# A change to a kernel

A Trainium2 kernel in raw Bass. Each change is traced through the code before it is run; then its result is given, and at the end why.

## The inputs

From the reference program:

~~~python
kernel_name = 'mk_adaln_ffn_d1_seqx_r4_5651e8'
_drawn_inputs = setup_inputs
def setup_inputs(seed: int=0):
    np.random.seed(seed)
    _w = jnp.asarray
    def _rec_inputs():
        import jax
        import jax.numpy as jnp
        _rk = jax.random.key(seed)
        x = 7.22e-05 + 1 * jax.random.normal(jax.random.fold_in(_rk, 1), (8, 512, 256), jnp.float32)
        _lenS = 512 - jax.random.randint(jax.random.fold_in(_rk, 7), (8,), 0, max(1, 512 // 4) + 1, jnp.int32)
        _lenS2 = 512 - jax.random.randint(jax.random.fold_in(_rk, 8), (8,), 0, max(1, 512 // 4) + 1, jnp.int32)
        cond_2048 = 0.997298 + 0.498944 * jax.random.normal(jax.random.fold_in(_rk, 11), (8, 512), jnp.float32)
        return (x, cond_2048)
    x, cond_2048 = _rec_inputs()
    def _L0_cond_setup():
        import jax, jax.numpy as jnp
        import numpy as np
        EPS_IN = 1e-05
        EPS_DM = 1e-08
        def _dcoef(weight, style):
            return jax.lax.rsqrt(jnp.einsum('oi,bi->bo', jnp.square(weight), jnp.square(style)) + EPS_DM)
        key = jax.random.key(seed)
        ks = jax.random.split(key, 7)
        B, S, H = (8, 256, 256)
        lim = 1.0 / np.sqrt(H)
        u = lambda k, shp: jax.random.uniform(k, shp, jnp.float32, -lim, lim)
        return {'x': jax.random.normal(ks[0], (B, S, H), jnp.float32), 'q_weight': u(ks[1], (H, H)), 'k_weight': u(ks[2], (H, H)), 'v_weight': u(ks[3], (H, H)), 'w_weight': u(ks[4], (H, H)), 'u_weight': u(ks[5], (H, H)), 'styles': jax.random.normal(ks[6], (B, 2 * H), jnp.float32) * 0.5 + 1.0, 'num_heads': 16}
    _L0_cond_all = _L0_cond_setup()
    _L0_cond_in = {k: v for k, v in _L0_cond_all.items() if k in ('q_weight', 'k_weight', 'v_weight', 'w_weight', 'u_weight')}
    del _L0_cond_all
    def _L0_ffn_setup():
        import jax, jax.numpy as jnp
        import numpy as np
        INT8_MAX = 127.0
        def _absmax_scale(x, axes):
            amax = jnp.max(jnp.abs(x), axis=axes, keepdims=True)
            return jnp.maximum(amax, 1e-12) / INT8_MAX
        key = jax.random.key(seed)
        k1, k2 = jax.random.split(key)
        lhs = jax.random.normal(k1, (4, 2048, 256), dtype=jnp.float32)
        rhs = jax.random.normal(k2, (256, 256), dtype=jnp.float32)
        return {'lhs': lhs, 'rhs': rhs}
    _L0_ffn_all = _L0_ffn_setup()
    _L0_ffn_in = {k: v for k, v in _L0_ffn_all.items() if k in ('rhs',)}
    del _L0_ffn_all
    return {'x': x, 'cond_2048': cond_2048, 'L0_cond_q_weight': _L0_cond_in['q_weight'], 'L0_cond_k_weight': _L0_cond_in['k_weight'], 'L0_cond_v_weight': _L0_cond_in['v_weight'], 'L0_cond_w_weight': _L0_cond_in['w_weight'], 'L0_cond_u_weight': _L0_cond_in['u_weight'], 'L0_ffn_rhs': _L0_ffn_in['rhs']}
def setup_inputs(seed=0):
    import zlib
    import numpy as np
    out = dict(_drawn_inputs(seed))
    spreads = {}
    factors = {}
    for name, (base, spread) in spreads.items():
        noise = np.random.default_rng([zlib.crc32(name.encode()), seed]).standard_normal(out[name].shape)
        drawn = base * np.exp(spread * noise) if base else spread * noise
        out[name] = jnp.asarray(drawn.astype(out[name].dtype))
    for name, factor in factors.items():
        out[name] = (out[name] * factor).astype(out[name].dtype)
    return out
~~~

## The kernel

This version passes the check below. Parts that the changes do not touch are left out, as marked.

~~~python
from contextlib import ExitStack
import concourse.bass as bass
from concourse import mybir
F32 = mybir.dt.float32
F32R = mybir.dt.float32r
BF16 = mybir.dt.bfloat16
I32 = mybir.dt.int32
ALU = mybir.AluOpType
ACT = mybir.ActivationFunctionType
AX = mybir.AxisListType
P = 128
INT8_MAX = 127.0
MAGIC = 1.5 * 2.0 ** 23
EPS_NORM, EPS_DEMOD, EPS_AMAX = 1e-5, 1e-8, 1e-12
SAFE_SCORE = 60.0
Q_PARTS = (0, 0, 1)
K_PARTS = (0, 1, 0)
PART_PRODUCTS = ((0, 0), (0, 1), (1, 0))
WQ, WK, WV, WW, WU = range(5)
class Tally:
    def __init__(self):
        self.count = 0
def step_fills(t, last):
    a, z, y = t + 1, t - 1, t - 2
    if t == 0:
        return [[("v", t, 1), ("v", t, 2)],
                [("v", t, 3), ("xt", a, 0), ("xt", a, 1)],
                [("q", a, 0), ("k", a, 0)],
                [("on", t, 0), ("rhs", 0, 0), ("q", a, 1)],
                [("k", a, 1)],
                [("on", t, 1), ("fold", a, 0), ("rhs", 0, 1)],
                [("norms", a, 0)],
                [("v", a, 0), ("on", t, 2), ("rhs", 0, 2)]]
    if t == last:
        return [[("v", t, 1), ("v", t, 2), ("on", z, 3)],
                [("v", t, 3), ("ot", z, 0), ("ot", z, 1)],
                [("ffn", y, 0), ("y", z, 0)],
                [("ffn", y, 1), ("on", t, 0), ("y", z, 1)],
                [("yqt", z, 0), ("on", t, 1)],
                [("yqt", z, 1), ("first features", t, 0)],
                [("ffn", z, 0), ("ffn", z, 1), ("y", t, 0), ("y", t, 1)],
                [("on", t, 2)]]
    ffn = [[("ffn", y, n)] if y >= 0 else [] for n in range(2)]
    return [[("v", t, 1), ("v", t, 2), ("on", z, 3)],
            [("v", t, 3), ("xt", a, 0), ("xt", a, 1)],
            [("ot", z, 0), ("q", a, 0), ("k", a, 0)],
            [("ot", z, 1), ("on", t, 0), ("q", a, 1)],
            ffn[0] + [("k", a, 1), ("y", z, 0)],
            ffn[1] + [("on", t, 1), ("fold", a, 0)],
            [("yqt", z, 0), ("y", z, 1), ("norms", a, 0)],
            [("v", a, 0), ("on", t, 2), ("yqt", z, 1)]]
def adaln_ffn_kernel(nc, x, cond, wq, wk, wv, ww, wu, rhs, out):
    B, S, H = x.shape
    NH, D = 16, H // 16
    KT = S // P
    HC = H // P
    G = NH // 4
    HG = P // D
    NB = len(Q_PARTS)
    BIAS = NB * D
    ROWS = BIAS + 2
    HALF = P // 2
    NP = NH // 2
    GP = NP // HC
    DV = 32
    ROUNDS = G * KT
    UNITS = 2 * ROUNDS
    SUPER = ROUNDS // 2
    RING = 3
    NW = 3
    M_USES = NH * KT + 1
    STACK = 2 * 2 * NB * 16
    SHIFT = 2 * 2 * 16
    ORDER = [("cond", 0, 0), ("sums", 0, 0), ("xt", 0, 0), ("xt", 0, 1), ("sums", 0, 1), ("rows", 0, 0), ("rows", 0, 1),
             ("fold", 0, 0), ("norms", 0, 0), ("v", 0, 0)]
    PROLOGUE_USES = len(ORDER)
    USES_BY = []
    for t in range(B):
        for fill in step_fills(t, B - 1):
            ORDER += fill
        USES_BY.append(len(ORDER))
    USE = {key: n for n, key in enumerate(ORDER)}
    assert len(USE) == len(ORDER)
    zero_dram = nc.dram_tensor("zero_dram", (2, NP, S), F32).ap()
    rows_dram = nc.dram_tensor("rows_dram", (B, 3, H), F32).ap()
    ctx = ExitStack()
    with ctx:
        def sb(name, shape, dt=F32):
            return ctx.enter_context(nc.sbuf_tensor(name, shape, dt))
        def sem(name):
            return ctx.enter_context(nc.semaphore(name))
        ident = sb("ident", [P, P])
        ones = sb("ones", [P, P])
        head_ones = sb("head_ones", [P, 32], BF16)
# ... lines 95 to 99 left out
        qk_w = sb("qk_w", [P, 2, 2, HC, H], F32R)
# ... lines 101 to 106 left out
        cond_t = sb("cond_t", [P, 2 * HC, B])
        cond_sq = sb("cond_sq", [P, 2 * HC, B])
        demod = sb("demod", [P, 5 * HC, B])
        demod_sum = sb("demod_sum", [P, 5 * HC, B])
        demod_t = sb("demod_t", [P, 5 * HC, B])
        cols = sb("cols", [P, B, 4])
        x_sb = sb("x_sb", [P, KT, H])
        rows = sb("rows", [P, 4, H])
        stats = sb("stats", [P, KT, 6])
        mv = sb("mv", [P, KT, 2])
        var_eps = sb("var_eps", [P, KT])
        rstd = sb("rstd", [P, KT])
        x_t = sb("x_t", [P, 2, HC, S], F32R)
        parts = sb("parts", [P, 4, 2, S], F32R)
        squares = sb("squares", [P, 4, S], BF16)
        norm_max = sb("norm_max", [P, 1])
        norm_row = sb("norm_row", [1, P])
        norm_prod = sb("norm_prod", [1, 2, HG])
        bound = sb("bound", [1, 1])
        flag = sb("flag", [1, 1], I32)
        wv_scaled = sb("wv_scaled", [P, HC, H])
        w_demod = sb("w_demod", [P, 2, HC, H])
        skip = sb("skip", [P, 2, KT, H])
        v_aug = sb("v_aug", [P, KT, NH, DV])
        q_stack = sb("q_stack", [P, 2, NP, S], F32R)
        k_stack = sb("k_stack", [P, 2, NP, S], F32R)
        row_max = sb("row_max", [P, KT, NH])
        shift = sb("shift", [NH, 2, S], F32R)
        probs = sb("probs", [P, RING, 4, S])
        o_t = sb("o_t", [P, G, S])
        probs_flat = probs[:, :, :, :].rearrange("p r j t -> p (r j t)")
        w_sq = probs_flat[:, 0:5 * HC * H].rearrange("p (m c i) -> p m c i", m=5, c=HC)
        zero_rows = probs_flat[0:2 * NP, 5 * HC * H:5 * HC * H + S]
        cond_nat = probs_flat[0:B, 5 * HC * H + S:5 * HC * H + S + 2 * H]
        inv_den = sb("inv_den", [P, KT, 4])
        o_nat = sb("o_nat", [P, KT, H])
        o_t2 = sb("o_t2", [P, 2, HC, S // 2])
        y_q = o_t2[:, :, :, :].rearrange("p i c t -> p (i c t)").rearrange("p (k o) -> p k o", k=KT)
        x_res = sb("x_res", [P, KT, H])
        res = sb("res", [P, KT, H])
        amax = sb("amax", [P, KT])
        y_scale = sb("y_scale", [P, 2, KT])
        y_inv = sb("y_inv", [P, KT])
        demod_rows = o_nat[:, :, :].rearrange("p k h -> p (k h)")[0:B, 0:3 * H].rearrange(
            "b (m o) -> b m o", m=3)
        y_qt = sb("y_qt", [P, HC, S], BF16)
        by_two = [o_t2[:, :, :, :].rearrange("p m c t -> p (m c t)").rearrange("p (m c i) -> p m c i", m=2, c=HC),
                  x_res[:, :, :].rearrange("p (m c) i -> p m c i", m=2)]
        w_nat = [by_two[0][:, 0, :, :], by_two[0][:, 1, :, :], wv_nat[:, :, :], by_two[1][:, 0, :, :], by_two[1][:, 1, :, :]]
        rhs_nat = res[:, 0:HC, :]
        rhs_t = skip[:, 1, 0:HC, :]
        rhs_diag = skip[:, 1, HC, :].rearrange("p (c o) -> p c o", c=HC)
        scores = ctx.enter_context(nc.psum_tensor("scores", [P, 4, S], F32))
        o_acc = ctx.enter_context(nc.psum_tensor("o_acc", [P, S], F32))
        work = ctx.enter_context(nc.psum_tensor("work", [P, NW, S], F32))
        def first_bank(m):
            return scores[:, m, :] if m < 4 else o_acc[:, :]
        w_loaded = [sem(f"w_loaded{m}") for m in range(5)]
        rhs_loaded, cond_loaded = sem("rhs_loaded"), sem("cond_loaded")
        first_x = [sem(f"first_x{i}") for i in range(2)]
        rows_stored, rows_loaded, style_loaded = sem("rows_stored"), sem("rows_loaded"), sem("style_loaded")
        x_loaded, res_loaded, pool_stored = sem("x_loaded"), sem("res_loaded"), sem("pool_stored")
        stack_loaded = [sem(f"stack_loaded{g}") for g in range(HC)]
        shift_loaded = sem("shift_loaded")
        zero_loaded = [sem(f"zero_loaded{par}") for par in range(2)]
        pool_setup, const_ready = sem("pool_setup"), sem("const_ready")
        k_cleared = sem("k_cleared")
        q_cleared = [sem(f"q_cleared{par}") for par in range(2)]
        demod_summed, root_ready, demod_ready = sem("demod_summed"), sem("root_ready"), sem("demod_ready")
        weight_ready, w_sq_ready, rhs_ready = sem("weight_ready"), sem("w_sq_ready"), sem("rhs_ready")
        cond_ready, split_hi, split_done = sem("cond_ready"), sem("split_hi"), sem("split_done")
        first_ready, first_hi, wu_ready, ww_ready = sem("first_ready"), sem("first_hi"), sem("wu_ready"), sem("ww_ready")
        cols_ready, demod_rows_ready = sem("cols_ready"), sem("demod_rows_ready")
        work_ready, work_freed = sem("work_ready"), sem("work_freed")
        wvs_ready, wd_ready = sem("wvs_ready"), sem("wd_ready")
        var_ready, rstd_ready, xn_ready, xt_ready = sem("var_ready"), sem("rstd_ready"), sem("xn_ready"), sem("xt_ready")
        hi_ready, low_ready, zero_stored = sem("hi_ready"), sem("low_ready"), sem("zero_stored")
        squares_ready, norms_summed, norms_ready = sem("squares_ready"), sem("norms_summed"), sem("norms_ready")
        flag_ready, fold_ready, v_ready = sem("flag_ready"), sem("fold_ready"), sem("v_ready")
        m_ready, m_freed = sem("m_ready"), sem("m_freed")
        shift_ready, last_stored = sem("shift_ready"), sem("last_stored")
        inverse_ready, demod_step = sem("inverse_ready"), sem("demod_step")
        st_ready, exp_done, pv_done, o_saved = sem("st_ready"), sem("exp_done"), sem("pv_done"), sem("o_saved")
        on_ready, ot_ready, yq_ready, yqt_ready = sem("on_ready"), sem("ot_ready"), sem("yq_ready"), sem("yqt_ready")
        res_ready, res_added = sem("res_ready"), sem("res_added")
        last_added, first_features = sem("last_added"), sem("first_features")
        features_t, integers_t, natural_t, product_t = sem("features_t"), sem("integers_t"), sem("natural_t"), sem("product_t")
        dve_step = sem("dve_step")
        spare = sem("spare")
        block = ctx.enter_context(nc.Block())
        @block.sync
        def _(sp):
# ... lines 199 to 208 left out
            def zero_shift(par):
                for e in range(2):
                    sp.dma_start(q_stack[e * HALF + BIAS:e * HALF + ROWS, par, :, :].bitcast(F32), zero_dram[:, :, :]
                                 ).then_inc(zero_loaded[par], 16)
            def load_stack(a, n, part):
# ... lines 214 to 216 left out
                for j in range(NB):
                    if which[j] == part:
                        for e in range(2):
                            rows_of = slice(e * HALF + j * D, e * HALF + (j + 1) * D)
                            sp.dma_start(stack[rows_of, a % 2, g * GP:(g + 1) * GP, :].bitcast(F32),
                                         parts[e * HALF:(e + 1) * HALF, n, part, :].bitcast(F32)
                                         ).then_inc(stack_loaded[g], 16)
            def load_shift(a):
# ... lines 225 to 228 left out
                with sp.Else():
# ... lines 230 to 232 left out
                    for j in range(2):
                        for e in range(2):
                            row = e * HALF + BIAS + j
# ... lines 236 to 242 left out
            sp.wait_ge(w_loaded[WK], 16)
# ... lines 244 to 247 left out
            sp.wait_ge(xt_ready, 2)
# ... lines 249 to 265 left out
            for t in range(B):
# ... lines 267 to 273 left out
                if a < B:
# ... lines 275 to 277 left out
                    if a + 1 < B:
                        wait(xt_ready, (a + 1) * 2)
# ... lines 280 to 297 left out
        def _(pool):
# ... lines 299 to 314 left out
            def demodulation():
                some = slice(2 * HC, 5 * HC)
# ... lines 317 to 346 left out
            def add_residual(z):
                pool.wait_ge(res_loaded, z * 16 + 16)
                for i in range(1 if z == B - 1 else 2):
                    two = slice(2 * i, 2 * i + 2)
# ... lines 351 to 367 left out
            for t in range(B):
                a, y = t + 1, t - 2
                if y >= 0:
                    pool.wait_ge(work_ready, USE[("y", y, 1)] + 1)
# ... lines 372 to 387 left out
        def _(act):
            act.dma_start(cond_nat, cond[:, :]).then_inc(cond_loaded, 16)
            for m, w in ((WQ, wq), (WK, wk)):
# ... lines 391 to 402 left out
            def first_features(c):
                use = USE[("xt", 0, c)]
                act.wait_ge(work_ready, use + 1)
                nc.scalar.activation(x_t[:, 0, c, :], work[:, use % NW, :], ACT.Copy).then_inc(first_hi, 1)
            squared(WQ)
            squared(WK)
            rounded(WQ, qk_w[:, 0, WQ, :, :], split_hi)
            rounded(WK, qk_w[:, 0, WK, :, :], split_hi)
            roots(slice(0, 2 * HC), 1)
# ... lines 412 to 417 left out
            roots(slice(2 * HC, 5 * HC), 2)
# ... lines 419 to 421 left out
            def high_part(a, n):
# ... lines 423 to 427 left out
                else:
                    use = USE[("k" if n % 2 else "q", a, n // 2)]
                    bank = work[:, use % NW, :]
                    act.wait_ge(work_ready, use + 1)
# ... lines 432 to 434 left out
            def load_first_keys(n, j):
                for e in range(2):
                    rows_of = slice(e * HALF + j * D, e * HALF + (j + 1) * D)
                    act.dma_start(k_stack[rows_of, 0, n // 2 * GP:(n // 2 + 1) * GP, :].bitcast(F32),
                                  parts[e * HALF:(e + 1) * HALF, n, 0, :].bitcast(F32)).then_inc(stack_loaded[n // 2], 16)
            def exponentials(r):
                for u in (2 * r, 2 * r + 1):
                    act.wait_ge(st_ready, u + 1)
                    if u % 2 == 0 and r >= RING:
                        act.wait_ge(pv_done, r - RING + 1)
                    pair = 2 * (u % 2)
                    nc.scalar.activation(probs[:, r % RING, pair:pair + 2, :], scores[:, pair:pair + 2, :],
                                         ACT.Exp).then_inc(exp_done, 1)
            def save_o(group):
                act.wait_ge(pv_done, KT * (group + 1))
                if group >= G:
                    act.wait_ge(work_ready, USE[("on", group // G - 1, group % G)] + 1)
                nc.scalar.activation(o_t[:, group % G, :], o_acc[:, :], ACT.Copy).then_inc(o_saved, 1)
            high_part(0, 0)
            high_part(0, 1)
            act.wait_ge(hi_ready, 2)
            act.wait_ge(k_cleared, 1)
            act.sem_inc(spare, 1)
            load_first_keys(1, 0)
            high_part(0, 2)
            load_first_keys(1, 2)
            high_part(0, 3)
            use = USE[("fold", 0, 0)]
            act.wait_ge(work_ready, use + 1)
            nc.scalar.activation(vs_w[:, 0, :, H:2 * H], work[:, use % NW, :].rearrange("p (c o) -> p c o", c=HC), ACT.Copy
                                 ).then_inc(first_hi, 1)
            act.wait_ge(hi_ready, 4)
            act.sem_inc(spare, 1)
            load_first_keys(3, 0)
            load_first_keys(3, 2)
            act.wait_ge(zero_stored, 16)
            act.sem_inc(spare, 1)
            for t in range(B):
                a = t + 1
                for i in range(SUPER):
                    exponentials(t * ROUNDS + 2 * i)
                    if i == 0 and t > 0:
                        save_o(t * G - 1)
                    if i in (2, 4, 6):
                        save_o(t * G + i // 2 - 1)
                    exponentials(t * ROUNDS + 2 * i + 1)
                    if a < B:
                        if i == 2:
                            high_part(a, 0)
                            high_part(a, 1)
                        if i == 3:
                            high_part(a, 2)
                        if i == 4:
                            high_part(a, 3)
            save_o(B * G - 1)
            act.wait_ge(features_t, 1)
            for i in range(2):
                nc.scalar.activation(o_t2[:, i, 1, :], scores[:, 1, 2 * i * P:2 * (i + 1) * P], ACT.Copy
                                     ).then_inc(ot_ready, 1)
            for i in range(2):
                act.wait_ge(integers_t, i + 1)
                nc.scalar.activation(y_qt[:, :, 2 * i * P:2 * (i + 1) * P],
                                     scores[:, 2 + i, :].rearrange("p (c t) -> p c t", c=HC), ACT.Copy, bias=-MAGIC
                                     ).then_inc(yqt_ready, 1)
        @block.vector
        def _(dve):
            chain, taken = Tally(), Tally()
            def link(instruction):
                instruction.then_inc(dve_step, 1)
                chain.count += 1
                dve.wait_ge(dve_step, chain.count)
            def ready(*key):
                use = USE[key]
                assert use == taken.count, key
                taken.count += 1
                dve.wait_ge(work_ready, use + 1)
                return work[:, use % NW, :]
            def split(hi, lo, value):
                link(nc.vector.tensor_copy(hi, value))
                link(nc.vector.tensor_tensor(lo, value, hi, ALU.subtract))
            def modulate(a):
                dve.wait_ge(x_loaded, a * 16)
                dve.wait_ge(style_loaded, a * 16 + 16)
                link(nc.vector.tensor_tensor(x_sb[:, :, :], x_sb[:, :, :],
                                             rows[:, 0, :].unsqueeze(1).broadcast_to([P, KT, H]), ALU.mult))
            def measure():
                for k in range(KT):
                    last = nc.vector.bn_stats(stats[:, k, :], x_sb[:, k, :])
                link(last)
                dve.sem_inc(spare, 1)
                for k in range(KT):
                    last = nc.vector.bn_aggr(mv[:, k, :], stats[:, k, :])
                link(last)
                nc.vector.tensor_scalar(var_eps[:, :], mv[:, :, 1], EPS_NORM, None, ALU.add).then_inc(var_ready, 1)
            def normalise_x(a):
                dve.wait_ge(rstd_ready, a + 1)
                for k in range(KT):
                    last = nc.vector.tensor_scalar(x_sb[:, k, :], x_sb[:, k, :], mv[:, k, 0:1], rstd[:, k:k + 1],
                                                   ALU.subtract, ALU.mult)
                last.then_inc(xn_ready, 1)
            def features(a, c):
                split(x_t[:, 0, c, :], x_t[:, 1, c, :], ready("xt", a, c))
                dve.sem_inc(work_freed, 1)
                dve.sem_inc(xt_ready, 1)
            def low_part(a, n):
                g = n // 2
                bank = scores[:, n, :] if a == 0 else ready("k" if n % 2 else "q", a, g)
                dve.wait_ge(hi_ready, a * 4 + (n + 1))
                if n % 2:
                    nc.vector.tensor_tensor(parts[:, n, 1, :], bank, parts[:, n, 0, :], ALU.subtract
                                            ).then_inc(low_ready, 1)
                else:
                    nc.vector.scalar_tensor_tensor(parts[:, n, 1, :], bank, cols[:, a, g:g + 1],
                                                   parts[:, n, 0, :], ALU.mult, ALU.subtract
                                                   ).then_inc(low_ready, 1)
                if a > 0:
                    dve.wait_ge(low_ready, a * 4 + (n + 1))
                    dve.sem_inc(work_freed, 1)
# ... lines 553 to 604 left out
            def normalise(z, g):
# ... lines 606 to 608 left out
                else:
                    bank = ready("on", z, g)
# ... lines 611 to 623 left out
            def output_features(z, i):
                link(nc.vector.tensor_copy(o_t2[:, i, :, :], ready("ot", z, i).rearrange("p (c t) -> p c t", c=HC)))
                dve.sem_inc(ot_ready, 1)
                dve.sem_inc(work_freed, 1)
            def quantise(z, i):
                two = slice(2 * i, 2 * i + 2)
# ... lines 630 to 653 left out
            def product(z, i):
# ... lines 655 to 659 left out
                else:
                    bank = ready("ffn", z, i)
# ... lines 662 to 710 left out
            qk_chunks, other_chunks = slice(0, 2 * HC), slice(2 * HC, 5 * HC)
            dve.wait_ge(style_loaded, 16)
            for i in range(2):
                two = slice(2 * i, 2 * i + 2)
# ... lines 715 to 725 left out
            rest(WQ, qk_w[:, 0, WQ, :, :], qk_w[:, 1, WQ, :, :], 1)
# ... lines 727 to 736 left out
            rest(WK, qk_w[:, 0, WK, :, :], qk_w[:, 1, WK, :, :], 2)
            for c in range(HC):
                bank = ready("xt", 0, c)
                dve.wait_ge(first_hi, c + 1)
                link(nc.vector.tensor_tensor(x_t[:, 1, c, :], bank, x_t[:, 0, c, :], ALU.subtract))
                dve.sem_inc(work_freed, 1)
                dve.sem_inc(xt_ready, 1)
# ... lines 744 to 748 left out
            low_part(0, 0)
            low_part(0, 1)
# ... lines 751 to 756 left out
            low_part(0, 2)
            low_part(0, 3)
            largest_norms(0)
            bank = ready("fold", 0, 0).rearrange("p (c o) -> p c o", c=HC)
            dve.wait_ge(first_hi, HC + 1)
            link(nc.vector.tensor_tensor(vs_w[:, 1, :, H:2 * H], bank, vs_w[:, 0, :, H:2 * H], ALU.subtract))
            dve.sem_inc(work_freed, 1)
            dve.sem_inc(fold_ready, 1)
            bound_flag(0)
            modulate(1)
            measure()
            v_and_skip(0, 0)
            row_shift(0)
            normalise_x(1)
            for t in range(B):
                a, z, y = t + 1, t - 1, t - 2
                v_and_skip(t, 1)
                v_and_skip(t, 2)
                if z >= 0:
                    normalise(z, 3)
                v_and_skip(t, 3)
                if t == B - 1:
                    output_features(z, 0)
                    output_features(z, 1)
                    product(y, 0)
                    quantise(z, 0)
                    product(y, 1)
                    normalise(t, 0)
                    quantise(z, 1)
                    integers(z, 0)
                    normalise(t, 1)
                    integers(z, 1)
                    first_chunk(t)
                    product(z, 0)
                    product(z, 1)
                    taken.count += 2
                    normalise(t, 2)
                    break
                features(a, 0)
                features(a, 1)
                if z >= 0:
                    output_features(z, 0)
                low_part(a, 0)
                low_part(a, 1)
                if z >= 0:
                    output_features(z, 1)
                normalise(t, 0)
                if t == 0:
                    right_features()
                low_part(a, 2)
                if a + 1 < B:
                    modulate(a + 1)
                if y >= 0:
                    product(y, 0)
                low_part(a, 3)
                if z >= 0:
                    quantise(z, 0)
                if y >= 0:
                    product(y, 1)
                normalise(t, 1)
                skip_matrix(a)
                if t == 0:
                    right_integers()
                if a + 1 < B:
                    measure()
                if z >= 0:
                    integers(z, 0)
                    quantise(z, 1)
                largest_norms(a)
                bound_flag(a)
                v_and_skip(a, 0)
                normalise(t, 2)
                if t == 0:
                    right_scales()
                if z >= 0:
                    integers(z, 1)
                row_shift(a)
                if a + 1 < B:
                    normalise_x(a + 1)
            normalise(B - 1, 3)
            quantise(B - 1, 0)
            quantise(B - 1, 1)
            product(B - 1, 0)
            product(B - 1, 1)
            dve.wait_ge(res_loaded, 16 * B)
            nc.vector.tensor_tensor(res[:, 2:4, :], res[:, 2:4, :], x_res[:, 2:4, :], ALU.add).then_inc(last_added, 1)
        @block.tensor
        def _(pe):
            def transpose(dst, src, rows=P):
                return nc.tensor.transpose(dst, src, ident[0:rows, 0:rows])
            def claim(*key):
                use = USE[key]
                if use >= NW:
                    pe.wait_ge(work_freed, use - NW + 1)
                return work[:, use % NW, :]
            def scores_of(r):
                t, g, kt = r // ROUNDS, r % ROUNDS // KT, r % KT
                if r % ROUNDS == 0:
                    if t >= 2:
                        pe.wait_ge(zero_loaded[t % 2], t // 2 * 32)
                    pe.wait_ge(shift_loaded, t * SHIFT + SHIFT)
                if r % (ROUNDS // HC) == 0:
                    pe.wait_ge(stack_loaded[r % ROUNDS // (ROUNDS // HC)], t * STACK + STACK)
                for u in (2 * r, 2 * r + 1):
                    if u >= 2:
                        pe.wait_ge(exp_done, u - 1)
                    for e in range(2):
                        top = e * HALF
                        last = nc.tensor.matmul(scores[:, 2 * (u % 2) + e, :],
                                                k_stack[top:top + ROWS, t % 2, 2 * g + u % 2, kt * P:(kt + 1) * P],
                                                q_stack[top:top + ROWS, t % 2, 2 * g + u % 2, :], start=True, stop=True)
                    last.then_inc(st_ready, 1)
            def values_of(r):
                t, g, kt = r // ROUNDS, r % ROUNDS // KT, r % KT
                if g == 0:
                    pe.wait_ge(v_ready, t * KT + kt + 1)
                if kt == 0 and r > 0:
                    pe.wait_ge(o_saved, r // KT)
                pe.wait_ge(exp_done, 2 * r + 2)
                for j in range(4):
                    last = nc.tensor.matmul(o_acc[DV * j:DV * (j + 1), :], v_aug[:, kt, 4 * g + j, :],
                                            probs[:, r % RING, j, :], start=(kt == 0), stop=(kt == KT - 1))
                last.then_inc(pv_done, 1)
            def x_transposed(a, c):
                if c == 0:
                    pe.wait_ge(xn_ready, a + 1)
                bank = claim("xt", a, c)
                for k in range(KT):
                    last = transpose(bank[:, k * P:(k + 1) * P], x_sb[:, k, c * P:(c + 1) * P])
                last.then_inc(work_ready, 1)
            def projected(kind, a, g):
                if kind == "q" and g == 0:
                    pe.wait_ge(xt_ready, a * 2 + 2)
                m = WQ if kind == "q" else WK
                if a == 0:
                    pe.wait_ge(split_done, m + 1)
                    if g == 1:
                        pe.wait_ge(split_done, 3)
                        pe.wait_ge(ww_ready, 1)
                    bank, done = scores[:, 2 * g + m, :], first_ready
                else:
                    bank, done = claim(kind, a, g), work_ready
                operands = [(qk_w[:, i, m, c, g * P:(g + 1) * P], x_t[:, j, c, :])
                            for c in range(HC) for i, j in PART_PRODUCTS]
                for n, (lhs, right) in enumerate(operands):
                    last = nc.tensor.matmul(bank, lhs, right, start=(n == 0), stop=(n == len(operands) - 1))
                last.then_inc(done, 1)
            def skip_matrix(a):
                pe.wait_ge(wvs_ready, a + 1)
                if a == 0:
                    pe.wait_ge(wu_ready, 1)
                bank = claim("fold", a, 0)
                for hc in range(HC):
                    for c in range(HC):
                        last = nc.tensor.matmul(bank[:, hc * H:(hc + 1) * H], wv_scaled[:, c, hc * P:(hc + 1) * P],
                                                wu_t[:, c, :], start=(c == 0), stop=(c == HC - 1))
                last.then_inc(work_ready, 1)
            def values(b, k):
                if k == 0:
                    pe.wait_ge(fold_ready, b + 1)
                bank = claim("v", b, k)
                operands = [(x_t[:, i, c, k * P:(k + 1) * P], vs_w[:, j, c, :])
                            for c in range(HC) for i, j in PART_PRODUCTS]
                for n, (lhs, right) in enumerate(operands):
                    last = nc.tensor.matmul(bank, lhs, right, start=(n == 0), stop=(n == len(operands) - 1))
                last.then_inc(work_ready, 1)
            def norms(a):
                pe.wait_ge(squares_ready, a * 4 + 4)
                bank = claim("norms", a, 0)
                for n in range(4):
                    last = nc.tensor.matmul(bank[32 * n:32 * (n + 1), :], head_ones[:, :], squares[:, n, :],
                                            start=True, stop=True)
                last.then_inc(norms_summed, 1)
            def norms_transposed(a):
                pe.wait_ge(norms_ready, a + 1)
                bank = work[:, USE[("norms", a, 0)] % NW, :]
                transpose(bank[0:1, 0:P], norm_max[:, :]).then_inc(work_ready, 1)
            def row_maxima(a, uses_done):
                pe.wait_ge(flag_ready, a + 1)
                pe.sem_inc(spare, 1)
                small = pe.value_load(flag[0:1, 0:1], min_val=0, max_val=1)
                with pe.If(small == 1):
                    pe.sem_inc(m_ready, M_USES)
                with pe.Else():
                    pe.wait_ge(work_freed, uses_done)
                    for g in range(HC):
                        pe.wait_ge(stack_loaded[g], a * STACK + STACK)
                    for k in range(KT):
                        for h in range(NH):
                            n = k * NH + h
                            if n >= NW:
                                pe.wait_ge(m_freed, a * M_USES + (n - NW + 1))
                            rows_of = slice(h // NP * HALF, h // NP * HALF + BIAS)
                            nc.tensor.matmul(work[:, n % NW, :], q_stack[rows_of, a % 2, h % NP, k * P:(k + 1) * P],
                                             k_stack[rows_of, a % 2, h % NP, :], start=True, stop=True
# ... lines 952 to 958 left out
            def to_natural(z, g):
# ... lines 960 to 962 left out
                else:
                    bank, done = claim("on", z, g), work_ready
# ... lines 965 to 973 left out
            def to_features(z, i):
                pe.wait_ge(on_ready, z * G + G)
                transpose_pair(claim("ot", z, i), o_nat, i, work_ready)
            def output(z, i):
# ... lines 978 to 980 left out
                bank = claim("y", z, i)
# ... lines 982 to 985 left out
                last.then_inc(work_ready, 1)
            def last_output(z, i, c):
                if c == 0:
                    pe.wait_ge(first_features, 1)
                    pe.wait_ge(wd_ready, z + 1)
                    bank = claim("y", z, i)
# ... lines 992 to 997 left out
                last.then_inc(work_ready if c == 0 else product_t, 1)
# ... lines 999 to 1002 left out
            def quantised_transposed(z, i):
# ... lines 1004 to 1006 left out
                else:
                    transpose_pair(claim("yqt", z, i), y_q, i, work_ready)
            def int_product(z, i):
# ... lines 1010 to 1012 left out
                else:
                    bank, done = claim("ffn", z, i), work_ready
                for k in range(2):
                    tok = slice((2 * i + k) * P, (2 * i + k + 1) * P)
# ... lines 1017 to 1019 left out
                last.then_inc(done, 1)
            def right_features():
                pe.wait_ge(rhs_loaded, 16)
                bank = claim("rhs", 0, 0)
                for kc in range(HC):
                    for c in range(HC):
                        last = transpose(bank[:, c * H + kc * P:c * H + (kc + 1) * P],
                                         rhs_nat[:, kc, c * P:(c + 1) * P])
                last.then_inc(work_ready, 1)
            def right_integers():
                pe.wait_ge(rhs_ready, 1)
                bank = claim("rhs", 0, 1)
                for c in range(HC):
                    for kc in range(HC):
                        last = transpose(bank[:, kc * H + c * P:kc * H + (c + 1) * P],
                                         rhs_t[:, c, kc * P:(kc + 1) * P])
                last.then_inc(work_ready, 1)
            def right_scales():
                bank = claim("rhs", 0, 2)
                for c in range(HC):
                    last = nc.tensor.matmul(bank[:, c * P:(c + 1) * P], ones[:, :], rhs_diag[:, c, :],
                                            start=True, stop=True)
                last.then_inc(work_ready, 1)
            def fill(t, i):
                a, z, y = t + 1, t - 1, t - 2
                first, last = t == 0, t == B - 1
                if i == 0:
                    values(t, 1)
                    values(t, 2)
                    if not first:
                        to_natural(z, 3)
                elif i == 1:
                    values(t, 3)
                    if last:
                        to_features(z, 0)
                        to_features(z, 1)
                    else:
                        x_transposed(a, 0)
                        x_transposed(a, 1)
                elif i == 2:
                    if last:
                        int_product(y, 0)
                        output(z, 0)
                    else:
                        if not first:
                            to_features(z, 0)
                        projected("q", a, 0)
                        projected("k", a, 0)
                elif i == 3:
                    if last:
                        int_product(y, 1)
                        to_natural(t, 0)
                        output(z, 1)
                    else:
                        if not first:
                            to_features(z, 1)
                        to_natural(t, 0)
                        if first:
                            right_features()
                        projected("q", a, 1)
                elif i == 4:
                    if last:
                        quantised_transposed(z, 0)
                        to_natural(t, 1)
                    else:
                        if y >= 0:
                            int_product(y, 0)
                        projected("k", a, 1)
                        if not first:
                            output(z, 0)
                elif i == 5:
                    if y >= 0 and not last:
                        int_product(y, 1)
                    if last:
                        quantised_transposed(z, 1)
                        pe.wait_ge(on_ready, t * G + 2)
                        one_chunk(claim("first features", t, 0), 0).then_inc(work_ready, 1)
                    else:
                        to_natural(t, 1)
                        skip_matrix(a)
                        if first:
                            right_integers()
                elif i == 6:
                    if last:
                        int_product(z, 0)
                        int_product(z, 1)
                        last_output(t, 0, 0)
                        last_output(t, 1, 0)
                    else:
                        if not first:
                            quantised_transposed(z, 0)
                            output(z, 1)
                        norms(a)
                else:
                    if last:
                        to_natural(t, 2)
                    else:
                        norms_transposed(a)
                        values(a, 0)
                        to_natural(t, 2)
                        if first:
                            right_scales()
                        else:
                            quantised_transposed(z, 1)
                        row_maxima(a, USES_BY[t])
            def keep_clock(bank, n):
                for _ in range(n):
                    nc.tensor.matmul(bank[:, 0:P], ones[:, :], ident[:, :], start=True, stop=True)
            pe.wait_ge(const_ready, 2)
            keep_clock(work[:, NW - 1, :], 8)
            pe.wait_ge(cond_loaded, 16)
            bank = claim("cond", 0, 0)
            for c in range(2 * HC):
                last = transpose(bank[:, c * B:(c + 1) * B], cond_nat[:, c * P:(c + 1) * P], rows=B)
            last.then_inc(work_ready, 1)
            keep_clock(work[:, NW - 1, :], 8)
            def transposed(m):
                pe.wait_ge(w_loaded[m], 16)
                for oc in range(HC):
                    for c in range(HC):
                        dst = first_bank(m)[:, c * H + oc * P:c * H + (oc + 1) * P]
                        if m in (WQ, WK):
# ... lines 1142 to 1153 left out
            transposed(WQ)
            transposed(WK)
            pe.wait_ge(cond_ready, 1)
            bank = claim("sums", 0, 0)
            summed(bank, WQ, 0)
            summed(bank, WK, 1).then_inc(work_ready, 1)
# ... lines 1160 to 1164 left out
            bank = claim("sums", 0, 1)
            summed(bank, WV, 0)
            summed(bank, WW, 1)
            summed(bank, WU, 2).then_inc(work_ready, 1)
            projected("q", 0, 0)
            projected("k", 0, 0)
            pe.wait_ge(demod_ready, 1)
            for n, ms in enumerate(((WV, WW), (WU,))):
                bank = claim("rows", 0, n)
                for i, m in enumerate(ms):
                    for g in range(HC):
                        last = transpose(bank[0:B, i * H + g * P:i * H + (g + 1) * P], demod[:, m * HC + g, :])
                last.then_inc(work_ready, 1)
            projected("q", 0, 1)
            projected("k", 0, 1)
# ... lines 1180 to 1212 left out
def kernel(**inputs):
# ... lines 1214 to 1219 left out
    for name in _INS:
        a = _np.ascontiguousarray(inputs[name])
        arrays[f"in_{name}_dram"] = a
        args.append(nc.dram_tensor(f"in_{name}_dram", a.shape, _mybir.dt.from_np(a.dtype), kind="ExternalInput").ap())
    shape = inputs['x'].shape
    o = nc.dram_tensor("out_0_dram", shape, _mybir.dt.float32, kind="ExternalOutput").ap()
# ... lines 1226 to 1228 left out
~~~

## The check

Each version is built for the chip and then run in the instruction-level simulator with its race detector on. The run must end, and the outputs must be finite and agree with the reference within bounds. A version can fail by a data race, a semaphore race, a deadlock, NaN or inf, wrong values, a read of memory that it has not written, or a refusal by the build. The simulator fills memory that was never written with NaN and refuses most reads of bytes that still belong to an earlier tile.

## Change 1, to the kernel above

~~~diff
--- before.py
+++ after.py
@@ -26,8 +26,8 @@
         return [[("v", t, 1), ("v", t, 2)],
                 [("v", t, 3), ("xt", a, 0), ("xt", a, 1)],
                 [("q", a, 0), ("k", a, 0)],
-                [("on", t, 0), ("rhs", 0, 0), ("q", a, 1)],
-                [("k", a, 1)],
+                [("on", t, 0), ("rhs", 0, 0)],
+                [("q", a, 1), ("k", a, 1)],
                 [("on", t, 1), ("fold", a, 0), ("rhs", 0, 1)],
                 [("norms", a, 0)],
                 [("v", a, 0), ("on", t, 2), ("rhs", 0, 2)]]
@@ -44,8 +44,8 @@
     return [[("v", t, 1), ("v", t, 2), ("on", z, 3)],
             [("v", t, 3), ("xt", a, 0), ("xt", a, 1)],
             [("ot", z, 0), ("q", a, 0), ("k", a, 0)],
-            [("ot", z, 1), ("on", t, 0), ("q", a, 1)],
-            ffn[0] + [("k", a, 1), ("y", z, 0)],
+            [("ot", z, 1), ("on", t, 0)],
+            ffn[0] + [("q", a, 1), ("k", a, 1), ("y", z, 0)],
             ffn[1] + [("on", t, 1), ("fold", a, 0)],
             [("yqt", z, 0), ("y", z, 1), ("norms", a, 0)],
             [("v", a, 0), ("on", t, 2), ("yqt", z, 1)]]
@@ -482,9 +482,8 @@
                         if i == 2:
                             high_part(a, 0)
                             high_part(a, 1)
-                        if i == 3:
+                        if i == 4:
                             high_part(a, 2)
-                        if i == 4:
                             high_part(a, 3)
             save_o(B * G - 1)
             act.wait_ge(features_t, 1)
@@ -803,11 +802,11 @@
                 normalise(t, 0)
                 if t == 0:
                     right_features()
-                low_part(a, 2)
                 if a + 1 < B:
                     modulate(a + 1)
                 if y >= 0:
                     product(y, 0)
+                low_part(a, 2)
                 low_part(a, 3)
                 if z >= 0:
                     quantise(z, 0)
@@ -901,6 +900,18 @@
                 for n, (lhs, right) in enumerate(operands):
                     last = nc.tensor.matmul(bank, lhs, right, start=(n == 0), stop=(n == len(operands) - 1))
                 last.then_inc(done, 1)
+            def both_projected(a, g):
+                if g == 0:
+                    pe.wait_ge(xt_ready, a * 2 + 2)
+                banks = [claim(kind, a, g) for kind in ("q", "k")]
+                operands = [(i, j, c) for c in range(HC) for i, j in PART_PRODUCTS]
+                for n, (i, j, c) in enumerate(operands):
+                    for m, e in ((WQ, 0), (WK, 1), (WQ, 1), (WK, 0)):
+                        rows_of = slice(e * HALF, (e + 1) * HALF)
+                        last = nc.tensor.matmul(banks[m], qk_w[rows_of, i, m, c, g * P:(g + 1) * P], x_t[rows_of, j, c, :],
+                                                start=(n == 0 and m == e), stop=(n == len(operands) - 1 and m != e))
+                        if n == len(operands) - 1 and m != e:
+                            last.then_inc(work_ready, 1)
             def skip_matrix(a):
                 pe.wait_ge(wvs_ready, a + 1)
                 if a == 0:
@@ -1063,8 +1074,7 @@
                     else:
                         if not first:
                             to_features(z, 0)
-                        projected("q", a, 0)
-                        projected("k", a, 0)
+                        both_projected(a, 0)
                 elif i == 3:
                     if last:
                         int_product(y, 1)
@@ -1076,7 +1086,6 @@
                         to_natural(t, 0)
                         if first:
                             right_features()
-                        projected("q", a, 1)
                 elif i == 4:
                     if last:
                         quantised_transposed(z, 0)
@@ -1084,7 +1093,7 @@
                     else:
                         if y >= 0:
                             int_product(y, 0)
-                        projected("k", a, 1)
+                        both_projected(a, 1)
                         if not first:
                             output(z, 0)
                 elif i == 5:
~~~

### Trace

1. Hunks in order.
- `step_fills`, t == 0: `("q", a, 1)` moves from step 3 to step 4, ahead of `("k", a, 1)`. This changes use numbers, and so `work` slots (use % 3) and `work_ready`/`work_freed` thresholds.
- `step_fills`, middle t: the same move, after `ffn[0]`.
- ScalarE: `high_part(a, 2)` moves from i == 3 to i == 4, before `high_part(a, 3)`.
- VectorE: `low_part(a, 2)` moves behind `modulate(a + 1)` and `product(y, 0)`.
- TensorE: new `both_projected(a, g)` claims two `work` banks and issues K=64 matmuls over partitions 0-63 and 64-127 of `qk_w` and `x_t`.
- `fill` i == 2, 3, 4: the `projected` calls become `both_projected(a, 0)` and `both_projected(a, 1)`.

2. Do the use numbers agree between queues? For t=0, step 3 lists on0, rhs0 and step 4 lists q1, k1. TensorE issues `to_natural(t, 0)`, `right_features()`, then `both_projected(a, 1)`. VectorE takes `normalise(t, 0)`, `right_features()`, `low_part(a, 2)`, `low_part(a, 3)`. For middle t with y >= 0 the list is ot1, on0, ffn0, q1, k1, y0. TensorE claims ot1, on0, ffn0, q1, k1, y0, and VectorE takes ot1, on0, product(y,0), q1, k1, quantise. For t=1 ffn0 is absent on all sides. `assert use == taken.count` holds, and `USES_BY` keeps its values because each step-set has the same length.

3. Can claiming two banks before any matmul lock up? `claim` waits for `work_freed >= use - 2`. For q1 = n-1 and k1 = n at t=2, ffn0 = n-2 and on0 = n-3. The k claim needs on0 freed, and VectorE frees on0 before it asks for q1. At t=0 the uses are on0, rhs0, q1, k1, and k1 again needs on0. At i == 2 with t >= 1, the uses are xt1, ot0, q0, k0, and k0 needs xt1, freed by `features(a, 1)`. At t=0, i == 2, the list is v3, xt0, xt1, q0, k0, so k0 needs xt0. No claim waits on a bank that its own later matmuls must fill.

4. Does the later y0 claim close? y0 = n+1 needs ffn0 freed. VectorE runs `product(y, 0)` before `low_part(a, 2)`, and `int_product(y, 0)` is issued before `both_projected(a, 1)`. That wait is met. The bodies of `product` and the SP loop that loads residuals and stacks are partly left out, so a dependence of a residual load on `low_part(a, 2)` cannot be checked here.

5. ScalarE: does `high_part(a, 2)` still come in order? It waits for `work_ready` at USE[q,a,1]+1, which step 4 now produces. The old code already waited for k1 of step 4 at i == 4, so the later position asks for nothing beyond that fill. VectorE's `low_part(a, 2)` waits for `hi_ready >= a*4 + 3`, which this call gives before `high_part(a, 3)`.

6. `modulate(a + 1)` keeps its place relative to `normalise_x` and `measure`. Its `x_sb` write still follows the `ready("xt", a, 1)` that proves TensorE's transposes of `x_sb` have finished. The order with `low_part(a, 2)` shares no buffer that is visible.

7. Arithmetic of `both_projected`. `HC` = 2 and there are 3 part products, so 6 operand triples times 4 matmuls is 24. Trip n=0: (q, e=0) start; (k, e=1) start; (q, e=1) add; (k, e=0) add. Middle trip n=3: all add. Last trip n=5: (q, e=1) stop and increment, then (k, e=0) stop and increment. The two 64-row halves sum to the full K=128 product. Each bank has one group and one `start`, so no second `first_mm` clears its bits. Operands are float32r, with start partitions 0 or 64, equal on both sides, which suits row tiling. q0 needs both x_t chunks and waits for `xt_ready >= a*2 + 2`.

8. Are the increments ordered? q's increment sits on (q, e=1) and k's on (k, e=0), which are different row tiles. The Trainium skill's page on TensorE says matmuls start and complete in program order even in different row groups. So k's increment cannot stand in for q's at `work_ready`, and q's increment covers its earlier matmuls.

9. Does anything keep two row tiles from writing one PSUM bank together? Bank q receives (q, e=0) from rows 0-63 and (q, e=1) from rows 64-127, over all 128 output partitions, S=512 columns. The only instruction between them is (k, e=1). The skill's PSUM page says different row tiles cannot access one bank at the same time, that software must order them, and that such writes into one bank × quadrant raise PSUM_COLLISION at four or more columns. No semaphore lies between the two.

10. Does the interleaving order them? (q, e=1) shares row tile 64-127 with (k, e=1), so it starts behind (k, e=1) in that tile. (k, e=1) uses another row tile than (q, e=0) and may overlap it. That pair begins about 4 ns apart, so (q, e=1) starts streaming near the moment (q, e=0) stops. But (q, e=0) still drains to PSUM after its last column enters, and in-order completion bounds only ends, not the start of (q, e=1). From trip n=0 to n=1, (q, e=1) is followed by (k, e=0) and then (q, e=0): the same gap. For bank k, (k, e=1) and (k, e=0) are separated by (q, e=1), the same again. Timing alone separates these writes.

11. Does an existing pattern differ? `scores_of` gives each row half its own bank, `2 * (u % 2) + e`, and `row_maxima` waits for `m_freed` before reusing a bank. The old `projected` used all 128 rows. `both_projected` is the first printed place where two row tiles accumulate into one bank without a wait.

12. Are later reads safe? ScalarE and VectorE read bank q only after its last matmul completes, while TensorE finishes in bank k. VectorE follows ScalarE by `hi_ready`. These are separate banks or ordered.

13. Weighing: use order, claims, accumulation flags, increments and operand placement close. What remains is the pair (q, e=0) and (q, e=1), and its twin in bank k, met first at t=0, fill 2. The staggering makes overlap short or absent in time, so a timing-based check could let it through. A check that wants an order across row tiles would report a PSUM conflict. The forecast leans to that conflict, with a pass as the near alternative.

Verdict before the run: it fails with a data race (chance of passing: 43 in 100).

### Result

The version failed with a data race.

~~~text
PsumBankConflict: PSUM bank conflict (core 0): PE WRITE(work) and the earlier PE WRITE(work) both use PSUM bank 5, partitions 0-31, and nothing orders them: the earlier instruction is PE instruction #180 and engine PE is only synchronized with PE instructions through #167. PSUM collision: two Tensor Engine matmuls from different row tiles (stationary operands at SBUF partitions 0 and 64, tiling mode 64x128) write the same PSUM bank quadrant (partitions 0-127 and 0-127) without ordering. The PE array runs different row tiles of one tiling mode concurrently; on trn2 this is NRT error 1004 (PSUM_COLLISION) at 4 or more fp32 columns per matmul and silently wrong sums at 1-2 columns.
Prior Instruction I-4924 :  PE Matmult wait:S[work_freed]>=14 out=[dt.float32@work_set:[[1536, 128], [1, 512]]] in=[dt.float32r@x_t_set:[[2048, 64], [1, 512]], dt.float32r@qk_w_set:[[2048, 64], [1, 128]]] start_tensor_calc=True stop_tensor_calc=False tile_size=(64, 128) tile_position=(0, 0) 
Current Instruction I-4926 :  PE Matmult out=[dt.float32@work_set:[[1536, 128], [1, 512]]] in=[dt.float32r@x_t_set+131072:[[2048, 64], [1, 512]], dt.float32r@qk_w_set+131072:[[2048, 64], [1, 128]]] start_tensor_calc=False stop_tensor_calc=False tile_size=(64, 128) tile_position=(64, 0) 
~~~

## Trying a fix

Step 9 found it. I-4924 is (q, e=0), at `tile_position=(0, 0)`; I-4926 is (q, e=1), at `(64, 0)`. Use 15 takes slot 0, PSUM bank 5. A repair that keeps both row tiles in one bank must order every change of row tile within both banks.

~~~diff
--- before.py
+++ after.py
@@ -193,4 +193,5 @@
         features_t, integers_t, natural_t, product_t = sem("features_t"), sem("integers_t"), sem("natural_t"), sem("product_t")
         dve_step = sem("dve_step")
+        halves_step = sem("halves_step")
         spare = sem("spare")
         block = ctx.enter_context(nc.Block())
@@ -901,4 +902,5 @@
                     last = nc.tensor.matmul(bank, lhs, right, start=(n == 0), stop=(n == len(operands) - 1))
                 last.then_inc(done, 1)
+            halves = Tally()
             def both_projected(a, g):
                 if g == 0:
@@ -906,11 +908,18 @@
                 banks = [claim(kind, a, g) for kind in ("q", "k")]
                 operands = [(i, j, c) for c in range(HC) for i, j in PART_PRODUCTS]
-                for n, (i, j, c) in enumerate(operands):
-                    for m, e in ((WQ, 0), (WK, 1), (WQ, 1), (WK, 0)):
-                        rows_of = slice(e * HALF, (e + 1) * HALF)
-                        last = nc.tensor.matmul(banks[m], qk_w[rows_of, i, m, c, g * P:(g + 1) * P], x_t[rows_of, j, c, :],
-                                                start=(n == 0 and m == e), stop=(n == len(operands) - 1 and m != e))
-                        if n == len(operands) - 1 and m != e:
-                            last.then_inc(work_ready, 1)
+                for swapped in range(2):
+                    for n, (i, j, c) in enumerate(operands):
+                        for m in (WQ, WK):
+                            e = (m + swapped) % 2
+                            rows_of = slice(e * HALF, (e + 1) * HALF)
+                            final = swapped == 1 and n == len(operands) - 1
+                            last = nc.tensor.matmul(banks[m], qk_w[rows_of, i, m, c, g * P:(g + 1) * P],
+                                                    x_t[rows_of, j, c, :], start=(swapped == 0 and n == 0), stop=final)
+                            if final:
+                                last.then_inc(work_ready, 1)
+                    if swapped == 0:
+                        last.then_inc(halves_step, 1)
+                        halves.count += 1
+                        pe.wait_ge(halves_step, halves.count)
             def skip_matrix(a):
                 pe.wait_ge(wvs_ready, a + 1)
~~~

Each bank now sees one row tile for six matmuls, then the other for six, with a completion wait between. The awaited matmul is last in program order, so it covers the other tile, as `scores_of` already relies on. Starts, stops and `work_ready` counts stay one per bank. The new risks are one more semaphore, the changed summation order, and a hidden fault in the two adjacent `work_ready` increments; a pass is likely. Chance of passing: 87 in 100.

The patched version passed the check.

The run confirms that one completion wait at the swap satisfies the check; a chip has not run the patched version. The patch cures the fault and keeps q and k paired on opposite row tiles. It gives up the swap of halves inside every triple and the overlap of matmuls across the one swap per call. The two adjacent `work_ready` increments passed with it. No hunk was tested alone.

## Why change 1 failed

The Trainium skill's page on PSUM gives the deciding rule: different row tiles may not write one bank quadrant at once, and software must order them. Queue order is not enough. Before the change, `projected` used 128-row operands, so each bank had a single row tile.

On a chip, the page reports error 1004 at four or more columns, and here there are 512. This exact interleaving was not run on a chip.

The trace in hindsight. The forecast was right, and by the true cause. Step 9 decided it: "No semaphore lies between the two", with the row-tile rule. Step 13 also placed it correctly "at t=0, fill 2".

One statement proves false. Step 1 says of the t == 0 hunk that it changes use numbers, but there `q` only crosses a list boundary: the flattened order on, rhs, q, k is the same before and after. Use numbers change only where `ffn[0]` is not empty, in the middle steps from t=2 on, where ffn0 and q1 swap. The forecast did not rest on this.

Step 10's timing estimate, with (q, e=1) starting near the moment (q, e=0) stops, was a guess. The result shows that the checker asks for an order and does not accept this staggering. Step 4 left a doubt about residual loads, which rest partly on left-out lines. The failing run stopped too early to answer it. The patched version keeps the later place of `low_part(a, 2)` and passed, so the check found no such fault.

To carry over. When a full-height matmul is split into row tiles that accumulate into one PSUM bank, check for a synchronising wait between writes from different row tiles. Issue order, or a matmul to another bank in between, does not supply that order.
